# A change to a kernel

A Trainium2 kernel in raw Bass. Each change is traced through the code before it is run; then its result is given, and at the end why.

## The inputs

From the reference program:

~~~python
kernel_name = 'mk_hybrid_d1_jaxref_r4_18c4ee'
~~~

The reference program's inputs, by name, type and shape:

~~~text
L0_attn_a_x: float32 [16, 512, 256]
L0_attn_a_Wq: float32 [256, 256]
L0_attn_a_Wk: float32 [256, 256]
L0_attn_a_Wv: float32 [256, 256]
L0_attn_a_Wo: float32 [256, 256]
L0_attn_b_Wq: float32 [256, 256]
L0_attn_b_bq: float32 [256]
L0_attn_b_Wk: float32 [256, 256]
L0_attn_b_bk: float32 [256]
L0_attn_b_Wv: float32 [256, 256]
L0_attn_b_bv: float32 [256]
L0_attn_b_Wf: float32 [16, 256]
L0_attn_b_bf: float32 [16]
L0_attn_b_Wo: float32 [256, 256]
L0_attn_b_bo: float32 [256]
L0_ffn_router_w: float32 [64, 256]
L0_ffn_w_gate: float32 [64, 256, 192]
L0_ffn_w_up: float32 [64, 256, 192]
L0_ffn_w_down: float32 [64, 192, 256]
L0_ffn_ws_gate_up: float32 [256, 384]
L0_ffn_ws_down: float32 [192, 256]
~~~

## The kernel

This version passes the check below. Parts that the changes do not touch are left out, as marked.

~~~python
import numpy as np
def wait(eng, sem, value):
    if not isinstance(value, int) or value > 0:
        eng.wait_ge(sem, value)
def passed_by(eng, passed):
    eng.sem_inc(passed, 1)
def walk(eng, total, trip, look_back, stages):
    deepest = max(lag for lag, _ in stages)
    lead = trip * -(-(deepest + look_back) // trip)
    def step(s, k, peeled):
        for lag, stage in stages:
            if not peeled or 0 <= s - lag < total:
# ... lines 13 to 22 left out
def attention_project(nc, dram, x_in, wq, wk, wv, const, ahead):
# ... lines 24 to 28 left out
    P, D, H, DK = 128, 256, 16, 16
    TPB, TRIP = 4, 8
    S = TPB * P
    SEQS = 16
    TILES = SEQS * TPB
    HALF = DK // 2
    with ExitStack() as ctx:
        def sb(name, shape, dt=fp32):
            return ctx.enter_context(nc.sbuf_tensor("a1_" + name, shape, dt))
        def pb(name, shape, dt=fp32):
            return ctx.enter_context(nc.psum_tensor("a1_" + name, shape, dt))
# ... lines 40 to 62 left out
        ps_x = pb("ps_x", [P, 2, P])
# ... lines 64 to 66 left out
        const_in, w_turned, w_copied, setup = sem("const_in"), sem("w_turned"), sem("w_copied"), sem("setup")
        x_loaded = [sem(f"x_loaded{k}") for k in range(TRIP)]
        stats_done, mv_done, ve_done, rstd_done, xn_done = (sem(n) for n in ("stats_done", "mv_done", "ve_done", "rstd_done", "xn_done"))
        x_turned, xnT_done, qk_projected, v_projected, v_copied = (sem(n) for n in ("x_turned", "xnT_done", "qk_projected", "v_projected", "v_copied"))
# ... lines 71 to 77 left out
        def _(sp):
# ... lines 79 to 87 left out
            def store_v(n, k):
                if k % TPB == TPB - 1:
                    sp.wait_ge(v_copied, n + 1)
                    first = (n - TPB + 1) * P
# ... lines 92 to 126 left out
        def _(dve):
# ... lines 128 to 147 left out
            def rotate(n, k):
# ... lines 149 to 153 left out
                heads = ps_qk[u][:].rearrange("p (h d) -> p h d", d=DK)
# ... lines 155 to 170 left out
        def _(act):
            for held, source in ahead:
                act.dma_start(held, source).then_inc(ahead_loaded, 16)
            def evacuate_x(n, k):
                j, u = k % TPB, k % 2
                act.wait_ge(x_turned, n + 1)
                wait(act, v_projected, n - 1)
                nc.scalar.activation(xnT[:, u], ps_x[:], ACT.Copy).then_inc(xnT_done, 1)
# ... lines 179 to 197 left out
        def _(pe):
# ... lines 199 to 205 left out
            def turn_x(n, k):
                j, u = k % TPB, k % 2
                pe.wait_ge(xn_done, n + 1)
                wait(pe, xnT_done, n)
                for c in range(2):
                    last = nc.tensor.transpose(ps_x[:, c, :], xn[:, j, c * P:(c + 1) * P], ident[:])
                last.then_inc(x_turned, 1)
# ... lines 213 to 231 left out
def attention_mix(nc, dram, x_in, x_out, const):
# ... lines 233 to 237 left out
    P, D, H, DK, S = 128, 256, 16, 16, 512
    SEQS, QT = 16, S // P
# ... lines 240 to 245 left out
    HALF = H // 2
    VW = 2 * DK
    L_TURN, L_MSPLIT, L_S, L_PV, L_OCOPY, L_OTURN, L_ONORM = 1, 2, 12, 17, 18, 19, 20
    L_ATT = L_ONORM + 1
    with ExitStack() as ctx:
        def sb(name, shape, dt=fp32):
            return ctx.enter_context(nc.sbuf_tensor("a2_" + name, shape, dt))
        def pb(name, shape, dt=fp32):
            return ctx.enter_context(nc.psum_tensor("a2_" + name, shape, dt))
# ... lines 255 to 287 left out
        class Head:
# ... lines 289 to 291 left out
            def count(self, per_period, extra):
                return self.base * per_period + extra
        def uses(step, first, period=PERIOD):
# ... lines 295 to 320 left out
        def _(sp):
            def load_qk(b, u, f):
                wait(sp, s_ready, 2 * (H * (b - 2) + HALF * (f + 1)))
                heads = slice(f * HALF, (f + 1) * HALF)
                for tiles, parts_of, half in ((qs, Q_PARTS, 0), (ks, K_PARTS, 2)):
                    for slot, part in enumerate(parts_of):
                        src = dram["parts"][b, 4 * part + half + f].rearrange("(h d) t -> d h t", d=DK)
                        sp.dma_start(tiles[u][slot * DK:(slot + 1) * DK, heads, :], src).then_inc(qk_loaded[u][f], 16)
            def load_m(b, u, f):
                wait(sp, m_low, 2 * b + f + 1)
                wait(sp, m_high, 2 * b + f + 1)
                heads = slice(f * HALF, (f + 1) * HALF)
                for part in range(2):
                    sp.dma_start(qs[u][K_MAX + part:K_MAX + part + 1, heads, :], m_parts[:, f, part, :]).then_inc(m_loaded[f], 16)
# ... lines 335 to 356 left out
        def _(pool):
# ... lines 358 to 375 left out
            def store(b, u):
                for q in range(2):
                    pool.wait_ge(added, 2 * b + q + 1)
                    pool.dma_start(x_out[bass.ds(b * S + q * 2 * P, 2 * P), :].rearrange("(t p) d -> p t d", p=P), xo[:, q]).then_inc(stored[q], 16)
# ... lines 380 to 383 left out
        def _(pe):
# ... lines 385 to 390 left out
            def max_products(t):
                def stage(n, step):
# ... lines 393 to 395 left out
                    wait(pe, max_done, n.count(QT * PERIOD, QT * n.k + t - 1))
# ... lines 397 to 399 left out
            def turn_max(n, step):
                if n.h % HALF != HALF - 1:
                    return
                pe.wait_ge(max_done, n.count(QT * PERIOD, QT * (n.k + 1)))
# ... lines 404 to 408 left out
            def scores(half):
                def stage(n, step):
# ... lines 411 to 413 left out
                    if h % HALF == 0 and half == 0:
                        pe.wait_ge(m_loaded[h // HALF], n.count(64, 32 * (n.k // H + 1)))
                    wait(pe, exp_done, n.count(2 * PERIOD, 2 * n.k + half - 1))
# ... lines 417 to 422 left out
            def mix_values(first):
                def stage(n, step):
                    if (n.h % 4 == 0) != first:
# ... lines 426 to 428 left out
                    if t == 0:
                        pe.wait_ge(exp_done, n.count(2 * PERIOD, 2 * n.k + 8))
                        wait(pe, o_copied, n.count(PERIOD // 4, group))
                        if n.h == 0:
                            pe.wait_ge(va_done, n.count(2, n.k // H + 1))
# ... lines 434 to 439 left out
            def turn_output(n, step):
# ... lines 441 to 443 left out
                pe.wait_ge(o_copied, n.count(PERIOD // 4, group + 1))
# ... lines 445 to 448 left out
            def turn_att(q):
                def stage(n, step):
                    if n.h != H - 1:
                        return
                    pe.wait_ge(o_normed, n.count(PERIOD // 4, n.k // 4 + 1))
# ... lines 454 to 459 left out
            def project(q):
                def stage(n, step):
                    if n.h != H - 1:
                        return
                    pe.wait_ge(attT_done, n.count(4, 2 * (n.k // H) + q + 1))
# ... lines 465 to 476 left out
        def _(dve):
# ... lines 478 to 482 left out
            def maxima(half):
                def stage(n, step):
                    for t in (2 * half, 2 * half + 1):
                        dve.wait_ge(max_ready, n.count(QT * PERIOD, QT * n.k + t + 1))
                        nc.vector.tensor_reduce(row_max[:, n.u, t, n.h:n.h + 1], ps_m[t % 2][:], AX.X, ALU.max).then_inc(max_done, 1)
                return stage
            def low_max(n, step):
# ... lines 490 to 492 left out
                dve.wait_ge(m_high, n.count(4, n.k // HALF + 1))
                nc.vector.scalar_tensor_tensor(m_parts[:, f, 1, :], ps_w[0:HALF].rearrange("p a b -> p (a b)"), -1.0, m_parts[:, f, 0, :],
                                               ALU.mult, ALU.subtract).then_inc(m_low, 1)
            def normalise(n, step):
# ... lines 497 to 499 left out
                dve.wait_ge(o_turned, n.count(PERIOD // 4, group + 1))
                heads = ps_w[:].rearrange("p t (j w) -> p t j w", w=VW)
                nc.vector.reciprocal(rden[:, group % 2], heads[:, :, :, DK]).then_inc(rden_done, 1)
                dve.wait_ge(rden_done, n.count(PERIOD // 4, group + 1))
                h0 = n.h - 3
                dst = att[:, n.u, :, h0 * DK:(h0 + 4) * DK].rearrange("p t (j d) -> p t j d", d=DK)
                over = rden[:, group % 2].rearrange("p t (j o) -> p t j o", o=1).to_broadcast([P, QT, 4, DK])
                nc.vector.tensor_tensor(dst, heads[:, :, :, 0:DK], over, ALU.mult).then_inc(o_normed, 1)
            def residual(q):
                def stage(n, step):
                    if n.h != H - 1:
                        return
                    dve.wait_ge(projected, n.count(4, 2 * (n.k // H) + q + 1))
                    if q == 0:
                        dve.wait_ge(xr_loaded[n.u], n.count(16, 16 * (n.k // PERIOD + 1)))
                    wait(dve, stored[q], n.count(32, 16 * (n.k // H)))
                    out = ps_w[:].rearrange("p a b -> p (a b)").rearrange("p (t d) -> p t d", d=D)
                    nc.vector.tensor_tensor(xo[:, q], out, xr[n.u][:, 2 * q:2 * q + 2, :], ALU.add).then_inc(added, 1)
# ... lines 518 to 521 left out
        def _(act):
            def high_max(n, step):
# ... lines 524 to 526 left out
                act.wait_ge(m_turned, n.count(4, n.k // HALF + 1))
                wait(act, m_loaded[f], n.count(64, 32 * (n.k // H)))
                nc.scalar.activation(m_parts[:, f, 0, :], ps_w[0:HALF].rearrange("p a b -> p (a b)"), ACT.Copy, scale=-1.0).then_inc(m_high, 1)
            def exponentials(n, step):
                group = n.k // 4
                if n.h % 4 == 0:
                    wait(act, pv_done, n.count(PERIOD, n.k - 4))
                for half in range(2):
                    act.wait_ge(s_ready, n.count(2 * PERIOD, 2 * n.k + half + 1))
                    nc.scalar.activation(probs[:, group % 2, n.h % 4, 2 * half:2 * half + 2, :], ps_s[half][:], ACT.Exp,
                                         scale=DK ** -0.5).then_inc(exp_done, 1)
            def copy_output(n, step):
# ... lines 539 to 541 left out
                act.wait_ge(pv_done, n.count(PERIOD, n.k + 1))
                wait(act, o_turned, n.count(PERIOD // 4, group - 1))
                nc.scalar.activation(o_sb[:, group % 2, :], ps_o[:], ACT.Copy).then_inc(o_copied, 1)
            def copy_att(q):
                def stage(n, step):
                    if n.h != H - 1:
                        return
                    act.wait_ge(att_turned, n.count(4, 2 * (n.k // H) + q + 1))
                    nc.scalar.activation(attT[:, q], ps_w[:], ACT.Copy).then_inc(attT_done, 1)
                return stage
            walk_heads(act, [(L_MSPLIT, high_max), (A_TURN[0] - H + 2, copy_att(0)), (A_TURN[1] - H + 2, copy_att(1)), (L_OCOPY, copy_output),
                       (L_S, exponentials)])
def moe_front(nc, tag, dram, x_in, x_out, const):
    from concourse import mybir
    from contextlib import ExitStack
    fp32, bf16 = mybir.dt.float32, mybir.dt.bfloat16
    ALU, ACT, AX = mybir.AluOpType, mybir.ActivationFunctionType, mybir.AxisListType
    P, D, T, E, SF, CAP = 128, 256, 8192, 64, 192, 128
    SR = SF - P
# ... lines 561 to 566 stand in the diff
    slots, slots_f = const["slots"], const["slots_f"]
    L_NORM, L_LOGITS, L_GATE = 1, 2, 3
    EARLY = ROUNDS // 2
    COUNTED = ROUNDS + L_GATE
    ASSIGN = [COUNTED + k // 2 for k in range(GROUPS)]
    def shared_at(r):
        return 2 * r + 2 if r < EARLY else r + EARLY + 2
    STEPS = shared_at(ROUNDS - 1) + 3
    with ExitStack() as ctx:
        def sb(name, shape, dt=fp32):
            return ctx.enter_context(nc.sbuf_tensor(f"{tag}f_" + name, shape, dt))
        def pb(name, shape, dt=fp32):
            return ctx.enter_context(nc.psum_tensor(f"{tag}f_" + name, shape, dt))
        def sem(name):
            return nc.alloc_semaphore(f"{tag}f_" + name)
        w_gu, w_d = const["ws_gate_up_sb"], const["ws_down_sb"]
        ident, rw_rows, spare_row = const["ident_sb"], const["rw_rows"], const["spare_row_sb"]
        rwT = sb("rwT", [P, 2, E])
        minus_half = sb("minus_half", [P, 1])
        eps = sb("eps", [P, 1])
        zeros = sb("zeros", [P, D + E])
        along = sb("along", [P, P])
        up_to = sb("up_to", [P, P], bf16)
        past = sb("past", [P, P], bf16)
        ones = sb("ones", [E, 1], bf16)
        later_tiles = sb("later_tiles", [P, 2 * E], bf16)
        x = sb("x", [P, XB, TPR, D])
        stats = sb("stats", [P, 2, TPR, 6])
        mean_var = sb("mean_var", [P, 2, TPR, 2])
# ... lines 596 to 609 stand in the diff
        count = sb("count", [P, E])
        number = sb("number", [P, E])
        empty = sb("empty", [P, E])
        act_g = sb("act_g", [P, 2, 2, S])
        hT = sb("hT", [P, 2, 2, S])
        xr = sb("xr", [P, 2, TPR, D])
# ... lines 616 to 622 stand in the diff
        x_loaded = [sem(f"x_loaded{k}") for k in range(XB)]
        xr_loaded = [sem(f"xr_loaded{k}") for k in range(2)]
        row_stored = [sem(f"row_stored{k}") for k in range(RB)]
        stored = [sem(f"stored{k}") for k in range(2)]
        (stats_done, mv_done, ve_done, rstd_done, xn_done, x_was_turned, x_kept, logits_ready, top8_done, logit_done, exp_done, chosen_done,
         picked_done, total_done, recip_done, gate_done, counted) = (sem(n) for n in (
             "stats_done", "mv_done", "ve_done", "rstd_done", "xn_done", "x_was_turned", "x_kept", "logits_ready", "top8_done", "logit_done",
             "exp_done", "chosen_done", "picked_done", "total_done", "recip_done", "gate_done", "counted"))
        (reached_done, rise_ready, rise_done, tiles_counted, place_ready, below_done, number_done, empty_done, slots_done) = (sem(n) for n in (
            "reached_done", "rise_ready", "rise_done", "tiles_counted", "place_ready", "below_done", "number_done", "empty_done", "slots_done"))
        gated, silu_done, h_done, down_done, down_copied, added = (sem(n) for n in (
            "gated", "silu_done", "h_done", "down_done", "down_copied", "added"))
        block = ctx.enter_context(nc.Block())
        def rounds_of(t, r):
            return t[r * S:(r + 1) * S, :].rearrange("(t p) d -> p t d", p=P)
        def in_turn(stages):
            for s in range(STEPS):
                for at, stage, items in stages:
                    for i in range(items):
                        if at(i) == s:
                            stage(i)
        @block.sync
        def _(sp):
            def load(s):
                wait(sp, xn_done, TPR * (s - XB + 1))
# ... lines 648 to 659 left out
            sp.wait_ge(setup, 3)
            sp.dma_start(dram["rows"][T:T + P, :], zeros[:]).then_inc(pad_stored, 16)
            in_turn([(lambda i: i, lambda i: load(i + XB - 1), ROUNDS - XB + 1), (shared_at, load_residual, ROUNDS),
                     (lambda i: i + L_GATE, store_rows, ROUNDS), (lambda r: shared_at(r) + 1, store, ROUNDS)])
            sp.wait_ge(pad_stored, 16)
            for k in range(RB):
                sp.wait_ge(row_stored[k], 16 * ROUNDS // RB)
            for k in range(2):
                sp.wait_ge(stored[k], 16 * ROUNDS // 2)
        @block.gpsimd
        def _(pool):
            nc.gpsimd.memset(minus_half[:], -0.5).then_inc(setup, 1)
# ... lines 672 to 681 stand in the diff
                                        ALU.add).then_inc(ve_done, 1)
                pool.wait_ge(ve_done, s + 1)
                wait(pool, xn_done, TPR * (s - 1))
                nc.gpsimd.tensor_tensor(rstd[:, s % 2], var_eps[:, s % 2], minus_half[:].rearrange("p (t o) -> p t o", o=1).to_broadcast([P, TPR, 1]),
                                        ALU.pow).then_inc(rstd_done, 1)
            def gates(s):
                pool.wait_ge(recip_done, s + 1)
                wait(pool, row_stored[s % RB], 16 * (s // RB))
                nc.gpsimd.tensor_tensor(row[:, s % RB, :, D:], picked[:, s % 2], total[:, s % 2].to_broadcast([P, TPR, E]), ALU.mult).then_inc(gate_done, 1)
            def add(r):
                pool.wait_ge(xr_loaded[r % 2], 16 * (r // 2 + 1))
                for q in range(2):
                    half = xo[:, r % 2, 2 * q:2 * q + 2, :]
                    pool.wait_ge(down_copied, 2 * r + q + 1)
                    nc.gpsimd.tensor_tensor(half, half, xr[:, r % 2, 2 * q:2 * q + 2, :], ALU.add).then_inc(added, 1)
            in_turn([(lambda i: i, inverse_deviation, ROUNDS), (lambda i: i + L_GATE, gates, ROUNDS), (lambda r: shared_at(r) + 1, add, ROUNDS)])
        @block.vector
        def _(dve):
            dve.wait_ge(w_turned, 1)
            nc.vector.tensor_copy(rwT[:], ps_x[:, :, 0:E]).then_inc(w_copied, 1)
            dve.wait_ge(w_turned, 2)
            nc.vector.tensor_copy(along[:], ps_l[:, 0:P]).then_inc(w_copied, 1)
            dve.wait_ge(w_copied, 2)
            nc.vector.tensor_scalar(up_to[:], along[:], spare_row[:], None, ALU.is_ge).then_inc(w_copied, 1)
            nc.vector.tensor_scalar(past[:], along[:], spare_row[:], None, ALU.is_lt).then_inc(w_copied, 1)
            def statistics(s):
                dve.wait_ge(x_loaded[s % XB], 16 * (s // XB + 1))
                for t in range(TPR):
                    nc.vector.bn_stats(stats[:, s % 2, t, :], x[:, s % XB, t, :]).then_inc(stats_done, 1)
            def aggregate(s):
                wait(dve, rstd_done, s - 1)
                wait(dve, xn_done, TPR * (s - 1))
                for t in range(TPR):
                    dve.wait_ge(stats_done, TPR * s + t + 1)
                    nc.vector.bn_aggr(mean_var[:, s % 2, t, :], stats[:, s % 2, t, :]).then_inc(mv_done, 1)
            def normalise(s):
# ... lines 718 to 720 left out
                for t in range(TPR):
                    nc.vector.tensor_scalar(row[:, s % RB, t, 0:D], x[:, s % XB, t, :], mean_var[:, s % 2, t, 0:1], rstd[:, s % 2, t],
                                            ALU.subtract, ALU.mult).then_inc(xn_done, 1)
            def eight_largest(s):
                dve.wait_ge(logits_ready, s + 1)
                for t in range(TPR):
                    nc.vector.max(top8[:, s % 2, t, :], ps_l[:, t * E:(t + 1) * E]).then_inc(top8_done, 1)
            def mark(s):
                for t in range(TPR):
                    dve.wait_ge(top8_done, TPR * s + t + 1)
                    nc.vector.match_replace(marked[:, s % 2, t, :], top8[:, s % 2, t, :], ps_l[:, t * E:(t + 1) * E], MARK)
            def shift(s):
                wait(dve, exp_done, s - 1)
                nc.vector.tensor_tensor(logit[:, s % 2], ps_l[:, 0:TPR * E].rearrange("p (t e) -> p t e", e=E),
# ... lines 735 to 741 stand in the diff
                nc.vector.scalar_tensor_tensor(picked[:, s % 2], marked[:, s % 2], MARK / 2, expd[:, s % 2], ALU.is_lt, ALU.mult).then_inc(picked_done, 1)
                dve.wait_ge(picked_done, s + 1)
                nc.vector.tensor_reduce(total[:, s % 2], picked[:, s % 2], AX.X, ALU.add).then_inc(total_done, 1)
                dve.wait_ge(total_done, s + 1)
                nc.vector.reciprocal(total[:, s % 2], total[:, s % 2]).then_inc(recip_done, 1)
            def hidden(r):
                wait(dve, down_done, 2 * (r - 1))
                dve.wait_ge(silu_done, 2 * r + 1)
                dve.wait_ge(gated, 3 * r + 2)
                nc.vector.tensor_tensor(hT[:, r % 2, 0, :], act_g[:, r % 2, 0, :], ps_h[1][:], ALU.mult).then_inc(h_done, 1)
                dve.wait_ge(silu_done, 2 * r + 2)
                nc.vector.tensor_tensor(hT[0:SR, r % 2, 1, :], act_g[0:SR, r % 2, 1, :], ps_h[2][SR:P, :], ALU.mult).then_inc(h_done, 1)
            def reach(k):
# ... lines 755 to 767 stand in the diff
            in_turn([(lambda i: i + L_NORM, normalise, ROUNDS), (lambda i: i + L_LOGITS, eight_largest, ROUNDS), (lambda i: i + L_LOGITS, mark, ROUNDS),
                     (lambda i: i + L_LOGITS, shift, ROUNDS), (lambda i: i + L_LOGITS, choose, ROUNDS), (lambda i: i, statistics, ROUNDS),
                     (lambda i: i, aggregate, ROUNDS), (lambda k: COUNTED, reach, GROUPS), (even, count_below, GROUPS),
# ... lines 771 to 777 stand in the diff
            for out in (slots, slots_f):
                nc.vector.scalar_tensor_tensor(out[:], number[:], float(-P), empty[:], ALU.add, ALU.add).then_inc(slots_done, 1)
            dve.wait_ge(slots_done, 2)
        @block.scalar
        def _(act):
# ... lines 783 to 789 stand in the diff
                act.wait_ge(logit_done, s + 1)
                wait(act, picked_done, s - 1)
                nc.scalar.activation(expd[:, s % 2], logit[:, s % 2], ACT.Exp).then_inc(exp_done, 1)
            def silu(r):
                wait(act, h_done, 2 * (r - 1))
                act.wait_ge(gated, 3 * r + 1)
                nc.scalar.activation(act_g[:, r % 2, 0, :], ps_h[0][:], ACT.Silu).then_inc(silu_done, 1)
                act.wait_ge(gated, 3 * r + 3)
                nc.scalar.activation(act_g[0:SR, r % 2, 1, :], ps_h[2][0:SR, :], ACT.Silu).then_inc(silu_done, 1)
            def copy_down(r):
                wait(act, stored[r % 2], 16 * (r // 2))
                for q in range(2):
                    act.wait_ge(down_done, 2 * r + q + 1)
                    nc.scalar.activation(xo[:, r % 2, 2 * q:2 * q + 2, :], ps_d[q][:], ACT.Copy).then_inc(down_copied, 1)
            def copy_rise(k):
                act.wait_ge(rise_ready, k + 1)
                wait(act, place_ready, k - 1)
                nc.scalar.activation(rise[:, k % 2], ps_x[0:E].rearrange("p c t -> p (c t)"), ACT.Copy).then_inc(rise_done, 1)
            in_turn([(lambda i: i + L_NORM, keep(0), ROUNDS), (lambda i: i + L_NORM, keep(1), ROUNDS), (lambda k: ASSIGN[k], copy_rise, GROUPS),
                     (lambda r: shared_at(r) + 1, copy_down, ROUNDS), (lambda i: i + L_LOGITS, exponential, ROUNDS), (shared_at, silu, ROUNDS)])
        @block.tensor
        def _(pe):
            for c in range(2):
                last = nc.tensor.transpose(ps_x[:, c, 0:E], rw_rows[:, c * P:(c + 1) * P], ident[0:E, 0:E])
# ... lines 814 to 820 stand in the diff
                    wait(pe, x_kept, 2 * s + q)
                    for t in range(2):
                        for c in range(2):
                            last = nc.tensor.transpose(ps_x[:, c, t * P:(t + 1) * P], row[:, s % RB, 2 * q + t, c * P:(c + 1) * P], ident[:])
                    last.then_inc(x_was_turned, 1)
                return stage
            def logits(s):
# ... lines 828 to 834 stand in the diff
            def count_tiles(s):
# ... lines 836 to 842 stand in the diff
                def stage(r):
                    if i == 0:
                        pe.wait_ge(x_kept, 2 * (r + 1))
                        wait(pe, silu_done, 2 * (r - 1) + 1)
# ... lines 847 to 853 stand in the diff
                def stage(r):
                    pe.wait_ge(h_done, 2 * (r + 1))
                    wait(pe, down_copied, 2 * (r - 1) + q + 1)
# ... lines 857 to 863 stand in the diff
                wait(pe, rise_done, k)
                pe.wait_ge(x_kept, 2 * ROUNDS)
# ... lines 866 to 895 stand in the diff
    from contextlib import ExitStack
    fp32, u32 = mybir.dt.float32, mybir.dt.uint32
    ALU, ACT = mybir.AluOpType, mybir.ActivationFunctionType
    P, D, T, E, F = 128, 256, 8192, 64, 192
    PAIRS, C = E // 2, 2
    FH = F // C
    WB, XB, YB, DB = 8, 8, 4, 6
    slots, slots_f = const["slots"], const["slots_f"]
    L_SAME, L_TURN, L_GU, L_TURN_H, L_DOWN, L_SCATTER = 2, 3, 4, 5, 6, 7
    with ExitStack() as ctx:
        def sb(name, shape, dt=fp32):
            return ctx.enter_context(nc.sbuf_tensor(f"{tag}e_" + name, shape, dt))
        def pb(name, shape, dt=fp32):
            return ctx.enter_context(nc.psum_tensor(f"{tag}e_" + name, shape, dt))
        def sem(name):
            return nc.alloc_semaphore(f"{tag}e_" + name)
        ident, spare_row = const["ident_sb"], const["spare_row_sb"]
        w_gu = sb("w_gu", [P, WB, 2, 2, C, F])
        w_d = sb("w_d", [FH, WB, 2, C, D])
        last_rows = sb("last_rows", [P, 1])
        aside = sb("aside", [P, E])
        same = sb("same", [P, DB, P])
# ... lines 918 to 923 left out
        hT = sb("hT", [FH, 2, 2, C, P])
        y = sb("y", [P, YB, 2, D])
        ps_r = pb("ps_r", [P, P])
        ps_x = pb("ps_x", [P, 2, C, P])
        ps_h = [pb(f"ps_h{j}", [P, 2, F]) for j in range(2)]
        ps_t = pb("ps_t", [P, 2, C, P])
        ps_y = [pb(f"ps_y{u}", [P, 2, D]) for u in range(2)]
        w_loaded = [sem(f"w_loaded{k}") for k in range(WB)]
        gathered = [sem(f"gathered{k}") for k in range(XB)]
        (rows_done, aside_done, spread_0, same_done, slots_1_done, x_turned, xT_done, h_ready, silu_done, h_done, h_turned, hT_done, y1_ready,
         y1_done, y0_ready, y0_done, scattered) = (sem(n) for n in (
             "rows_done", "aside_done", "spread_0", "same_done", "slots_1_done", "x_turned", "xT_done", "h_ready", "silu_done", "h_done",
             "h_turned", "hT_done", "y1_ready", "y1_done", "y0_ready", "y0_done", "scattered"))
        block = ctx.enter_context(nc.Block())
        def in_turn(stages):
            for s in range(PAIRS + max(lag for lag, _ in stages)):
                for lag, stage in stages:
                    if 0 <= s - lag < PAIRS:
                        stage(s - lag)
        @block.sync
        def _(sp):
            def load(i):
                k = i % WB
                wait(sp, y0_ready, i - WB + 1)
                for m, w in enumerate((w_gate, w_up)):
                    sp.dma_start(w_gu[:, k, :, m], w[2 * i:2 * i + 2].rearrange("e (p c) f -> p e c f", c=C)).then_inc(w_loaded[k], 16)
                sp.dma_start(w_d[:, k], w_down[2 * i:2 * i + 2].rearrange("e (p c) d -> p e c d", c=C)).then_inc(w_loaded[k], 16)
            in_turn([(0, load)])
        @block.gpsimd
        def _(pool):
# ... lines 954 to 959 left out
            def scatter(i):
# ... lines 961 to 964 left out
                for j, index in ((1, slots_1[:, i:i + 1]), (0, slots[:, 2 * i:2 * i + 1])):
                    pool.indirect_dma_start(x_out[:, :], bass.IndirectOffsetOnAxis(index, 0), y[:, i % YB, j, :], None,
                                            compute_op=ALU.add).then_inc(scattered, 16)
            in_turn([(L_SCATTER, scatter), (0, gather)])
            pool.wait_ge(scattered, 32 * PAIRS)
        @block.tensor
        def _(pe):
            def spread_first(i):
                wait(pe, same_done, i)
                nc.tensor.matmul(ps_r[:], slots_f[:, 2 * i:2 * i + 1].to_broadcast([P, P]), ident[:], start=True, stop=True).then_inc(spread_0, 1)
            def turn(i):
                pe.wait_ge(gathered[i % XB], 32 * (i // XB + 1))
                wait(pe, xT_done, i)
                for j in range(2):
                    for c in range(C):
                        last = nc.tensor.transpose(ps_x[:, j, c, :], xg[:, i % XB, j, c:D:C], ident[:])
                last.then_inc(x_turned, 1)
            def gate_up(j):
                def stage(i):
                    if j == 0:
                        pe.wait_ge(w_loaded[i % WB], 48 * (i // WB + 1))
                        pe.wait_ge(xT_done, i + 1)
                    wait(pe, h_done, 2 * (i - 1) + j + 1)
                    for c in range(C):
                        last = nc.tensor.matmul(ps_h[j][:], xgT[:, i % 2, j, c, :], w_gu[:, i % WB, j, :, c, :], start=c == 0, stop=c == C - 1)
                    last.then_inc(h_ready, 1)
                return stage
# ... lines 992 to 998 left out
            def down_second(i):
                pe.wait_ge(hT_done, i + 1)
                wait(pe, y0_done, i - 1)
                for c in range(C):
                    last = nc.tensor.matmul(ps_y[i % 2][:, 1, :], hT[:, i % 2, 1, c, :], w_d[:, i % WB, 1, c, :], start=c == 0, stop=c == C - 1)
                last.then_inc(y1_ready, 1)
            def down_first(i):
                pe.wait_ge(y1_done, i + 1)
                pe.wait_ge(same_done, i + 1)
                for c in range(C):
                    nc.tensor.matmul(ps_y[i % 2][:, 0, :], hT[:, i % 2, 0, c, :], w_d[:, i % WB, 0, c, :], start=c == 0, stop=False)
                nc.tensor.matmul(ps_y[i % 2][:, 0, :], same[:, i % DB, :], y[:, i % YB, 1, :], start=False, stop=True).then_inc(y0_ready, 1)
            in_turn([(L_DOWN, down_second), (L_TURN, turn), (L_GU, gate_up(0)), (L_DOWN, down_first), (L_GU, gate_up(1)), (L_TURN_H, turn_h),
                     (L_SAME, spread_first)])
        @block.scalar
        def _(act):
            def copy_x(i):
                act.wait_ge(x_turned, i + 1)
                wait(act, h_ready, 2 * (i - 1))
                nc.scalar.activation(xgT[:, i % 2], ps_x[:], ACT.Copy).then_inc(xT_done, 1)
            def silu(j):
                def stage(i):
                    act.wait_ge(h_ready, 2 * i + j + 1)
                    wait(act, h_done, 2 * (i - 2) + j + 1)
                    nc.scalar.activation(act_g[:, i % 2, j, :], ps_h[j][:, 0, :], ACT.Silu).then_inc(silu_done, 1)
                return stage
            def copy_h(i):
                act.wait_ge(h_turned, i + 1)
                wait(act, y0_ready, i - 1)
                nc.scalar.activation(hT[:, i % 2], ps_t[0:FH], ACT.Copy).then_inc(hT_done, 1)
# ... lines 1029 to 1032 left out
            in_turn([(L_DOWN, copy_second), (L_TURN, copy_x), (L_GU, silu(0)), (L_GU, silu(1)), (L_TURN_H, copy_h)])
        @block.vector
        def _(dve):
            nc.vector.tensor_scalar(last_rows[:], spare_row[:], float(T), None, ALU.add).then_inc(rows_done, 1)
            dve.wait_ge(rows_done, 1)
            nc.vector.tensor_scalar(aside[:], slots_f[:], -1.0, last_rows[:], ALU.mult, ALU.add).then_inc(aside_done, 1)
            dve.wait_ge(aside_done, 1)
            def compare(i):
                dve.wait_ge(spread_0, i + 1)
                wait(dve, y0_ready, i - DB + 1)
                nc.vector.tensor_scalar(same[:, i % DB, :], ps_r[:], slots_f[:, 2 * i + 1:2 * i + 2], None, ALU.is_equal, ALU.add,
                                        accum_out=repeated[:, i:i + 1]).then_inc(same_done, 1)
            def set_aside(i):
                dve.wait_ge(same_done, i + 1)
                nc.vector.scalar_tensor_tensor(slots_1[:, i:i + 1], aside[:, 2 * i + 1:2 * i + 2], repeated[:, i:i + 1], slots_f[:, 2 * i + 1:2 * i + 2],
                                               ALU.mult, ALU.add).then_inc(slots_1_done, 1)
            def hidden(j):
                def stage(i):
# ... lines 1051 to 1053 left out
                    nc.vector.scalar_tensor_tensor(h[:, i % 2, j, :], act_g[:, i % 2, j, :], xg[:, i % XB, j, D + e:D + e + 1], ps_h[j][:, 1, :],
                                                   ALU.mult, ALU.mult).then_inc(h_done, 1)
# ... lines 1056 to 1061 left out
def forget_attention(nc, x_in, x_out, const):
# ... lines 1063 to 1067 left out
    P, D, H, DK, B = 128, 256, 16, 16, 8
    STEPS, COLS, GROUPS = 16, 8, 64
    SG = 4
    VB = 12
    VW = 2 * DK
# ... lines 1073 to 1077 left out
    L_NORM, L_TURN, L_VF, L_LOGS, L_FEED, L_PHI, L_UPTO, L_EXPAND, L_S, L_PV, L_OUT, L_ADD = 1, 2, 3, 4, 6, 7, 8, 10, 11, 12, 13, 14
    def place(h):
        return h % 8 // PAIR * 4 + h // 8 * PAIR + h % PAIR
    with ExitStack() as ctx:
        def sb(name, shape, dt=fp32):
            return ctx.enter_context(nc.sbuf_tensor("b_" + name, shape, dt))
        def pb(name, shape, dt=fp32):
            return ctx.enter_context(nc.psum_tensor("b_" + name, shape, dt))
# ... lines 1086 to 1141 left out
        setup, masks_done, w_turned, w_copied = (sem(n) for n in ("setup", "masks_done", "w_turned", "w_copied"))
# ... lines 1143 to 1154 left out
        def in_turn(stages):
            for s in range(GROUPS + max(lag for lag, _ in stages)):
                for lag, stage in stages:
                    if 0 <= s - lag < GROUPS:
                        stage(s - lag)
        @block.sync
        def _(sp):
# ... lines 1162 to 1168 left out
            for k in range(B):
                sp.wait_ge(stored[k], 16 * GROUPS // B)
        @block.gpsimd
        def _(pool):
            nc.gpsimd.memset(minus_half[:], -0.5).then_inc(setup, 1)
            nc.gpsimd.memset(eps[:], 1e-5).then_inc(setup, 1)
            nc.gpsimd.memset(v_aug[:], 0.0).then_inc(setup, 1)
            pool.wait_ge(setup, 3)
            nc.gpsimd.memset(v_aug[:, :, :, DK:DK + 1], 1.0).then_inc(setup, 1)
            def inverse_deviation(n):
                pool.wait_ge(mv_done, n + 1)
                nc.gpsimd.tensor_tensor(var_eps[:, n % 2], mean_var[:, n % 4, 1:2], eps[:], ALU.add).then_inc(ve_done, 1)
# ... lines 1181 to 1183 left out
            def log_gates(n):
                pool.wait_ge(log_done, n // SG + 1)
                wait(pool, sums_ready, n - 1)
                nc.gpsimd.tensor_tensor(log_upto[:, n % 2], log_f[:, n // SG % 2, n % SG, :].rearrange("p (h o) -> p h o", o=1).to_broadcast([P, H, STEPS]),
                                        upto[:].rearrange("p (o t) -> p o t", o=1).to_broadcast([P, H, STEPS]), ALU.mult).then_inc(upto_done, 1)
            def expand(r):
                def stage(n):
# ... lines 1191 to 1193 left out
                    heads = slice(4 * r, 4 * r + 4)
                    nc.gpsimd.tensor_tensor(spread[:, n % 2, heads].rearrange("p h t c -> p (h t) c"),
                                            decay[:, n % 3, heads].rearrange("p h (t o) -> p (h t) o", o=1).to_broadcast([P, 4 * STEPS, COLS]),
                                            own[:].rearrange("p (o t) -> p o t", o=1).to_broadcast([P, 4, P]), ALU.mult).then_inc(spread_done, 1)
# ... lines 1198 to 1201 left out
        def _(dve):
            nc.vector.tensor_reduce(odd_even[:], head_rows[:].rearrange("p (i j) -> p j i", j=PAIR), AX.X, ALU.add).then_inc(masks_done, 1)
            nc.vector.tensor_reduce(den_row[:], ident[:, DK:P:VW], AX.X, ALU.add).then_inc(masks_done, 1)
            nc.vector.tensor_reduce(first_row[:], ident[:, 0:32 * TERMS:32], AX.X, ALU.add).then_inc(masks_done, 1)
            nc.vector.tensor_scalar(minus_b[:], b_qk[:], -1.0, None, ALU.mult).then_inc(masks_done, 1)
            nc.vector.tensor_scalar(plus_one[:], b_qk[:], 1.0, None, ALU.add).then_inc(masks_done, 1)
# ... lines 1208 to 1212 left out
            nc.vector.tensor_scalar(den_eps[:], den_row[:], 1e-6, None, ALU.mult).then_inc(masks_done, 1)
            nc.vector.tensor_scalar(no_exp[:], odd_even[:], -NO_EXP, NO_EXP, ALU.mult, ALU.add).then_inc(masks_done, 1)
            nc.vector.tensor_scalar(far[:], odd_even[:], -FAR, FAR, ALU.mult, ALU.add).then_inc(masks_done, 1)
            nc.vector.tensor_copy(first_rows[:], first_row[:].to_broadcast([P, P])).then_inc(masks_done, 1)
            nc.vector.tensor_copy(b_terms[:], b_rest[:]).then_inc(masks_done, 1)
            dve.wait_ge(masks_done, 13)
            for half in range(HALVES):
                nc.vector.tensor_scalar(q_plus_one[:, half, :], far[:], plus_one[:, half:half + 1], None, ALU.add).then_inc(masks_done, 1)
# ... lines 1221 to 1244 left out
            def normalise(n):
                dve.wait_ge(rstd_done, n + 1)
                wait(dve, x_turned, n - 3)
                nc.vector.tensor_scalar(xn[:, n % 4, :], xt[:, n % HOLD, :], mean_var[:, n % 4, 0:1], rstd[:, n % 4],
                                        ALU.subtract, ALU.mult).then_inc(xn_done, 1)
            def negative_gates(n):
                if n % SG == SG - 1:
# ... lines 1252 to 1255 left out
                    nc.vector.scalar_tensor_tensor(abs_f[:, u], low_f[:, u], 2.0, z_f[:, u], ALU.mult, ALU.subtract).then_inc(abs_done, 1)
# ... lines 1257 to 1275 left out
            def weigh(r):
                def stage(n):
# ... lines 1278 to 1281 left out
                    heads = slice(4 * r, 4 * r + 4)
# ... lines 1283 to 1293 left out
            def add(n):
# ... lines 1295 to 1349 left out
        def _(pe):
# ... lines 1351 to 1362 left out
            def project_values(n):
                sg, at = n // SG, n % SG * P
# ... lines 1365 to 1370 left out
            def turn_x(n):
                pe.wait_ge(xn_done, n + 1)
                wait(pe, f_copied, n + L_TURN - L_VF + 1)
                wait(pe, xnT_done, n)
                wait(pe, decay_done, n + L_TURN - L_UPTO)
                for c in range(2):
                    last = nc.tensor.transpose(ps_a[:, c * P:(c + 1) * P], xn[:, n % 4, c * P:(c + 1) * P], ident[:])
                last.then_inc(x_turned, 1)
# ... lines 1379 to 1429 left out
def held_constants(nc, ctx, a):
    from concourse import mybir
    fp32 = mybir.dt.float32
    P, D, E, SF, STEPS = 128, 256, 64, 192, 16
# ... lines 1434 to 1442 left out
    gate_up = hold("ws_gate_up_sb", [P, 2, 3, P])
# ... lines 1444 to 1448 left out
    down = hold("ws_down_sb", [P, 2, D])
# ... lines 1450 to 1459 left out
    for name, parts in (("b_vf", "vf"), ("b_o", "o")):
        tile, at = hold(name, [P, sum(a["L0_attn_b_b" + m].shape[0] for m in parts)]), 0
# ... lines 1462 to 1469 left out
def program(nc, a):
# ... lines 1471 to 1473 left out
    P, D, T, E, SEQS, S = 128, 256, 8192, 64, 16, 512
# ... lines 1475 to 1502 left out
def constants():
    P, S, DK, T = 128, 512, 16, 8192
# ... lines 1505 to 1528 left out
    data = {name: np.ascontiguousarray(inputs[name]) for name in _INS}
# ... lines 1530 to 1539 left out
~~~

## The check

Each version is built for the chip and then run in the instruction-level simulator with its race detector on. The run must end, and the outputs must be finite and agree with the reference within bounds. A version can fail by a data race, a semaphore race, a deadlock, NaN or inf, wrong values, a read of memory that it has not written, or a refusal by the build. The simulator fills memory that was never written with NaN and refuses most reads of bytes that still belong to an earlier tile.

## Change 1, to the kernel above

~~~diff
--- before.py
+++ after.py
@@ -561,6 +561,7 @@
     TILES, TPR = T // P, 4
     ROUNDS, S = TILES // TPR, TPR * P
     XB, RB = 3, 4
+    XT = 10
     MARK = -1e30
     GROUP = 4
     GROUPS = E // GROUP
@@ -596,14 +597,14 @@
         var_eps = sb("var_eps", [P, 2, TPR, 1])
         rstd = sb("rstd", [P, 2, TPR, 1])
         row = sb("row", [P, RB, TPR, D + E])
-        x_turned = sb("x_turned", [P, 2, T])
+        x_turned = sb("x_turned", [P, 2, XT * S])
         top8 = sb("top8", [P, 2, TPR, 8])
         marked = sb("marked", [P, 2, TPR, E])
         logit = sb("logit", [P, 2, TPR, E])
         expd = sb("expd", [P, 2, TPR, E])
         picked = sb("picked", [P, 2, TPR, E])
         total = sb("total", [P, 2, TPR, 1])
-        chosen = sb("chosen", [P, 1 + TILES, E], bf16)
+        chosen = sb("chosen", [P, E, 1 + TILES], bf16)
         reached = sb("reached", [E, E, CAP], bf16)
         rise = sb("rise", [E, 2, GROUP, P], bf16)
         below = sb("below", [P, 2, P])
@@ -616,7 +617,7 @@
         xo = sb("xo", [P, 2, TPR, D])
         ps_x = pb("ps_x", [P, 2, 2 * P])
         ps_l = pb("ps_l", [P, TPR * P])
-        ps_c = pb("ps_c", [P, 4, E])
+        ps_c = pb("ps_c", [P, TPR * P])
         ps_h = [pb(f"ps_h{i}", [P, S]) for i in range(3)]
         ps_d = [pb(f"ps_d{q}", [P, 2, D]) for q in range(2)]
         setup, w_turned, w_copied, pad_stored = (sem(n) for n in ("setup", "w_turned", "w_copied", "pad_stored"))
@@ -672,10 +673,14 @@
             nc.gpsimd.memset(eps[:], 1e-5).then_inc(setup, 1)
             nc.gpsimd.memset(zeros[:], 0.0).then_inc(setup, 1)
             nc.gpsimd.memset(ones[:], 1.0).then_inc(setup, 1)
-            nc.gpsimd.memset(chosen[:, 0, :], 0.0).then_inc(setup, 1)
+            nc.gpsimd.memset(chosen[:, :, 0:1], 0.0).then_inc(setup, 1)
             nc.gpsimd.memset(later_tiles[:, 0:E], 0.0).then_inc(setup, 1)
             nc.gpsimd.memset(later_tiles[:, E:2 * E], 1.0).then_inc(setup, 1)
             pool.wait_ge(setup, 7)
+            nc.gpsimd.memset(hT[SR:P, :, 1, :], 0.0).then_inc(setup, 1)
+            pool.wait_ge(setup, 8)
+            nc.gpsimd.memset(w_d[SR:P, 1, :], 0.0).then_inc(setup, 1)
+            pool.wait_ge(setup, 9)
             def inverse_deviation(s):
                 pool.wait_ge(mv_done, TPR * (s + 1))
                 nc.gpsimd.tensor_tensor(var_eps[:, s % 2], mean_var[:, s % 2, :, 1:2], eps[:].rearrange("p (t o) -> p t o", o=1).to_broadcast([P, TPR, 1]),
@@ -735,7 +740,7 @@
                                         top8[:, s % 2, :, 0:1].to_broadcast([P, TPR, E]), ALU.subtract).then_inc(logit_done, 1)
             def choose(s):
                 dve.wait_ge(logit_done, s + 1)
-                nc.vector.tensor_scalar(chosen[:, 1 + TPR * s:1 + TPR * (s + 1), :], marked[:, s % 2], MARK / 2, None, ALU.is_lt).then_inc(chosen_done, 1)
+                nc.vector.tensor_scalar(chosen[:, :, 1 + TPR * s:1 + TPR * (s + 1)], marked[:, s % 2].rearrange("p t e -> p e t"), MARK / 2, None, ALU.is_lt).then_inc(chosen_done, 1)
             def pick(s):
                 dve.wait_ge(exp_done, s + 1)
                 wait(dve, gate_done, s - 1)
@@ -755,13 +760,13 @@
                 dve.wait_ge(counted, 1)
                 heads = slice(GROUP * k, GROUP * (k + 1))
                 nc.vector.tensor_tensor(reached[:, heads, :], along[0:E, :].rearrange("p (o s) -> p o s", o=1).to_broadcast([E, GROUP, CAP]),
-                                        ps_c[0:E, 0, heads].rearrange("p (e o) -> p e o", o=1).to_broadcast([E, GROUP, CAP]), ALU.is_ge).then_inc(reached_done, 1)
+                                        ps_c[0:E, heads].rearrange("p (e o) -> p e o", o=1).to_broadcast([E, GROUP, CAP]), ALU.is_ge).then_inc(reached_done, 1)
             def count_below(k):
                 dve.wait_ge(place_ready, k + 1)
                 for j in range(GROUP):
                     e = GROUP * k + j
                     wait(dve, below_done, e - 1)
-                    nc.vector.tensor_scalar(below[:, e % 2, :], ps_l[:, j * P:(j + 1) * P], spare_row[:], None, ALU.is_le, ALU.add,
+                    nc.vector.tensor_scalar(below[:, e % 2, :], (ps_l, ps_c)[k % 2][:, j * P:(j + 1) * P], spare_row[:], None, ALU.is_le, ALU.add,
                                             accum_out=count[:, e:e + 1]).then_inc(below_done, 1)
             even = lambda k: ASSIGN[k] if k % 2 == 0 else -1
             odd = lambda k: ASSIGN[k] if k % 2 else -1
@@ -771,7 +776,7 @@
                      (lambda i: i + L_GATE, pick, ROUNDS), (shared_at, hidden, ROUNDS), (odd, count_below, GROUPS)])
             dve.wait_ge(below_done, E)
             dve.wait_ge(tiles_counted, 1)
-            nc.vector.scalar_tensor_tensor(number[:], ps_c[:, 1, :], float(P), count[:], ALU.mult, ALU.add).then_inc(number_done, 1)
+            nc.vector.scalar_tensor_tensor(number[:], ps_x[:, 0, 0:E], float(P), count[:], ALU.mult, ALU.add).then_inc(number_done, 1)
             dve.wait_ge(number_done, 1)
             nc.vector.tensor_scalar(empty[:], number[:], float(T + P) - 0.5, spare_row[:], ALU.is_gt, ALU.mult).then_inc(empty_done, 1)
             dve.wait_ge(empty_done, 1)
@@ -783,7 +788,8 @@
             def keep(q):
                 def stage(s):
                     act.wait_ge(x_was_turned, 2 * s + q + 1)
-                    first = (TPR * s + 2 * q) * P
+                    wait(act, gated, 3 * (s - XT + 1))
+                    first = (TPR * (s % XT) + 2 * q) * P
                     nc.scalar.activation(x_turned[:, :, first:first + 2 * P], ps_x[:], ACT.Copy).then_inc(x_kept, 1)
                 return stage
             def exponential(s):
@@ -814,7 +820,7 @@
             last.then_inc(w_turned, 1)
             nc.tensor.matmul(ps_l[:, 0:P], spare_row[:].to_broadcast([P, P]), ident[:], start=True, stop=True).then_inc(w_turned, 1)
             pe.wait_ge(w_copied, 4)
-            pe.wait_ge(setup, 7)
+            pe.wait_ge(setup, 9)
             def turn_x(q):
                 def stage(s):
                     pe.wait_ge(xn_done, TPR * s + 2 * q + 2)
@@ -828,7 +834,7 @@
                 pe.wait_ge(x_kept, 2 * (s + 1))
                 wait(pe, logit_done, s)
                 for t in range(TPR):
-                    at = (TPR * s + t) * P
+                    at = (TPR * (s % XT) + t) * P
                     for c in range(2):
                         last = nc.tensor.matmul(ps_l[:, t * E:(t + 1) * E], x_turned[:, c, at:at + P], rwT[:, c, :], start=c == 0, stop=c == 1)
                 last.then_inc(logits_ready, 1)
@@ -836,7 +842,7 @@
                 pe.wait_ge(chosen_done, s + 1)
                 for t in range(TPR):
                     n = TPR * s + t
-                    last = nc.tensor.matmul(ps_c[0:E, 0, :], later_tiles[:, E - 1 - n:2 * E - 1 - n], chosen[:, 1 + n, :], start=n == 0, stop=n == TILES - 1)
+                    last = nc.tensor.matmul(ps_c[0:E, 0:E], later_tiles[:, E - 1 - n:2 * E - 1 - n], chosen[:, :, 1 + n], start=n == 0, stop=n == TILES - 1)
                 if s == ROUNDS - 1:
                     last.then_inc(counted, 1)
             def gate_up(i):
@@ -847,7 +853,7 @@
                     else:
                         wait(pe, h_done, 2 * (r - 1) + i)
                     for c in range(2):
-                        last = nc.tensor.matmul(ps_h[i][:], w_gu[:, c, i, :], x_turned[:, c, r * S:(r + 1) * S], start=c == 0, stop=c == 1)
+                        last = nc.tensor.matmul(ps_h[i][:], w_gu[:, c, i, :], x_turned[:, c, r % XT * S:(r % XT + 1) * S], start=c == 0, stop=c == 1)
                     last.then_inc(gated, 1)
                 return stage
             def down(q):
@@ -857,7 +863,7 @@
                     for t in range(2):
                         at = (2 * q + t) * P
                         nc.tensor.matmul(ps_d[q][:, t, :], hT[:, r % 2, 0, at:at + P], w_d[:, 0, :], start=True, stop=False)
-                        last = nc.tensor.matmul(ps_d[q][:, t, :], hT[0:SR, r % 2, 1, at:at + P], w_d[0:SR, 1, :], start=False, stop=True)
+                        last = nc.tensor.matmul(ps_d[q][:, t, :], hT[:, r % 2, 1, at:at + P], w_d[:, 1, :], start=False, stop=True)
                     last.then_inc(down_done, 1)
                 return stage
             def climb(k):
@@ -866,30 +872,29 @@
                 for j in range(GROUP):
                     e = GROUP * k + j
                     out = ps_x[0:E].rearrange("p c t -> p (c t)")[:, j * P:(j + 1) * P]
-                    nc.tensor.matmul(out, chosen[:, 1:1 + TILES, e], up_to[:], start=True, stop=False)
-                    last = nc.tensor.matmul(out, chosen[:, 0:TILES, e], past[:], start=False, stop=True)
+                    nc.tensor.matmul(out, chosen[:, e, 1:1 + TILES], up_to[:], start=True, stop=False)
+                    last = nc.tensor.matmul(out, chosen[:, e, 0:TILES], past[:], start=False, stop=True)
                 last.then_inc(rise_ready, 1)
             def find_place(k):
                 pe.wait_ge(rise_done, k + 1)
-                pe.wait_ge(reached_done, k + 1)
-                wait(pe, below_done, GROUP * k)
+                pe.wait_ge(reached_done, GROUPS)
+                wait(pe, below_done, GROUP * (k - 1))
                 for j in range(GROUP):
                     e = GROUP * k + j
-                    last = nc.tensor.matmul(ps_l[:, j * P:(j + 1) * P], reached[:, e, :], rise[:, k % 2, j, :], start=True, stop=True)
+                    last = nc.tensor.matmul((ps_l, ps_c)[k % 2][:, j * P:(j + 1) * P], reached[:, e, :], rise[:, k % 2, j, :], start=True, stop=True)
                 last.then_inc(place_ready, 1)
             def count_reached(k):
-                pe.wait_ge(reached_done, GROUPS)
+                pe.wait_ge(rise_done, GROUPS)
                 for e in range(E):
-                    last = nc.tensor.matmul(ps_c[:, 1, e:e + 1], reached[:, e, :], ones[:], start=True, stop=True)
+                    last = nc.tensor.matmul(ps_x[:, 0, e:e + 1], reached[:, e, :], ones[:], start=True, stop=True)
                 last.then_inc(tiles_counted, 1)
             even = lambda k: ASSIGN[k] if k % 2 == 0 else -1
             odd = lambda k: ASSIGN[k] if k % 2 else -1
             down_at = lambda r: shared_at(r) + 1
-            in_turn([(lambda i: i + L_LOGITS, logits, ROUNDS), (even, climb, GROUPS), (down_at, down(0), ROUNDS), (lambda i: i + L_GATE, count_tiles, ROUNDS),
-                     (even, find_place, GROUPS), (odd, climb, GROUPS), (down_at, down(1), ROUNDS),
-                     (lambda i: i + L_NORM, turn_x(0), ROUNDS), (shared_at, gate_up(0), ROUNDS), (odd, find_place, GROUPS),
-                     (lambda i: i + L_NORM, turn_x(1), ROUNDS),
-                     (shared_at, gate_up(1), ROUNDS), (shared_at, gate_up(2), ROUNDS), (lambda i: COUNTED + 1, count_reached, 1)])
+            in_turn([(lambda i: i + L_LOGITS, logits, ROUNDS), (lambda i: i + L_NORM, turn_x(0), ROUNDS), (even, climb, GROUPS),
+                     (down_at, down(0), ROUNDS), (shared_at, gate_up(0), ROUNDS), (lambda i: i + L_NORM, turn_x(1), ROUNDS), (even, find_place, GROUPS),
+                     (odd, climb, GROUPS), (down_at, down(1), ROUNDS), (shared_at, gate_up(1), ROUNDS), (odd, find_place, GROUPS),
+                     (shared_at, gate_up(2), ROUNDS), (lambda i: i + L_GATE, count_tiles, ROUNDS), (lambda i: STEPS - 1, count_reached, 1)])
 def moe_experts(nc, tag, dram, x_out, w_gate, w_up, w_down, const):
     import concourse.bass as bass
     from concourse import mybir
~~~

### Trace

1. Hunks in order.
- `XT = 10`; `x_turned` becomes `[P, 2, XT * S]`, `chosen` becomes `[P, E, 1 + TILES]`, `ps_c` becomes `[P, TPR * P]`.
- Pool: memset of `chosen[:, :, 0:1]`, new memsets of `hT[SR:P, :, 1, :]` and `w_d[SR:P, 1, :]`, `setup` reaches 9.
- DVE: `choose` writes transposed; `reach` reads `ps_c[0:E, heads]`; `count_below` alternates `ps_l`/`ps_c`; `number` reads `ps_x[:, 0, 0:E]`.
- ACT: `keep` waits on `gated` and indexes `s % XT`.
- PE: waits `setup` 9; `logits`, `gate_up` use the ring; `count_tiles`, `climb` use the new `chosen`; `down` contracts over 128 rows; `find_place` alternates banks and changes two waits; `count_reached` moves to `ps_x`, waits `rise_done`, runs at `STEPS - 1`; the PE stage list is reordered.

2. Sizes. `x_turned` falls from 65536 to 40960 bytes per partition. `chosen` is 64·65·2 = 8320 bytes both ways. PSUM: `ps_x` 2048 bytes, `ps_l` 2048, `ps_c` now 512·4 = 2048, three `ps_h`, two `ps_d`: eight banks, each output within one bank. Space closes.

3. Ring of `x_turned`. Is a slot overwritten before its readers finish? Readers of round r are `logits(r)` at step r+2 and `gate_up(r)` at `shared_at(r)` = 2r+2 for r<8. `keep(10)` waits `gated >= 3`, which is `gate_up(2)` of round 0. `logits(0)` is also in step 2 but first in the list, so it precedes; matmuls complete in program order, as the Trainium skill's TensorE page states. For s=12 the value is 9, `gate_up(2)` of round 2 at step 6, after `logits(2)` at step 4. For s=15 it is 18, round 5 at PE step 12, while `keep(15)` is at ACT step 16. Highest `first` is (4·9+2)·128 = 4864, ending at 5120, in bounds. Rounds 6 to 15 are never overwritten: slots 6–9 hold 6–9, slots 0–5 hold 10–15. `gate_up(0)` waits `x_kept >= 2(r+1)`, so round 10 reads slot 0 after its refill. `gated` has one incrementing engine. The wait sits behind PE work of earlier steps only, so no cycle comes from it.

4. `chosen`. `choose(s)` writes `[P, 64, 4]` from `marked` rearranged to `p e t`, the same shape. `count_tiles` reads column 1+n with step 65: for n=0 column 1, for n=63 column 64. `climb` takes `[e, 1:65]` and `[e, 0:64]`, 64 columns each; column 0 comes from the memset, covered by `pe.wait_ge(setup, 9)`. An offset such as 65e+1 is a multiple of the 2-byte element, as the SBUF page requires. `choose(1)` can run beside `count_tiles(0)`; columns 5–8 against 1–4 are different bytes, though interleaved. The pool's column 0 is ordered before DVE anyway, since `logits` stands behind `setup` 9. For `climb`, the PE has passed `chosen_done >= 16` in `count_tiles(15)` at step 18, and `climb(0)` is at 19.

5. `down` over 128 rows. Could rows 64–127 carry NaN or old values? `hT[SR:P, :, 1, :]` zeroes both ring slots, all S columns; of `hT[:, :, 1, :]`, `hidden` writes only `hT[0:SR, r % 2, 1, :]`, disjoint. `w_d[SR:P, 1, :]` is zeroed on all D columns. PE waits 9, so both precede every `down`. The added products are 0·0. Both operands start at partition 0 with 128 partitions, and SBUF memsets are legal on GpSimd. The loader of `ws_down_sb` is left out; there are only 192 rows, and `w_d[0:SR, 1, :]` was the read part.

6. `ps_c` as second placement bank. `count_tiles` accumulates in columns 0:64 with start at n=0 only; nothing else starts a group in that bank until `find_place(1)`. That stage waits `reached_done >= GROUPS`, after all 16 DVE reads by `reach`. The sum is not destroyed. `find_place(0)` writes `ps_l`: the last readers `mark(15)` and `shift(15)` precede `choose(15)`, which waits `logit_done >= 16`, and `chosen_done >= 16` reached the PE.

7. Reuse distance. `find_place(2)` writes `ps_l` and waits `below_done >= 4`, all of `count_below(0)`. `find_place(3)` writes `ps_c` at `below_done >= 8`, all of `count_below(1)`. For k=15 the value is 56, the end of `count_below(13)`. DVE runs groups 0,1,2,… in order (even, then odd each step). DVE reading one bank while PE writes the other is no collision. `rise[k % 2]` is still held by `place_ready >= k - 1`.

8. Could the reordered PE list deadlock? Step 18: `gate_up(8)`, then `count_tiles(15)` gives `counted`. Step 19: `climb(0)`; `down(0)` for r=8 needs `h_done` 18 from DVE step 18 and `down_copied` 15 from ACT step 17; `gate_up(0)` for r=9 needs `silu_done` 17; `find_place(0)` needs `rise_done` 1 and the reaches, whose `counted` is already given; `climb(1)` needs `rise_done` 1; `find_place(1)` needs `rise_done` 2. ACT does `copy_rise(0)`, `copy_rise(1)`, `copy_down(8)`, `silu(9)`; `copy_rise(1)` needs only `climb(1)`. `silu(9)` finally needs `gated` 30, after `find_place(1)`, which needs nothing from `silu(9)`. DVE `count_below(0)`, `hidden(9)`, `count_below(1)` then close. Step 20 has `find_place(3)` needing `below_done` 8 from DVE step 19. No cycle.

9. Early steps with `turn_x(0)` moved up. Step 2: `logits(0)` needs `x_kept` 2 from step 1; `turn_x(0)` for s=1 needs `xn_done` 6, first DVE stage of step 2. `turn_x(1)` stands behind `down(0)` and `gate_up(0)`, whose waits belong to earlier steps. ACT's `keep(1)` waits only for that. The lines of `normalise`'s waits are left out and unchanged.

10. `count_reached`. `shared_at(15)` = 25, `STEPS` = 28, so it runs at 27; `ASSIGN[15]` = 26. `rise_done >= 16` means ACT has read `ps_x` for the last climb. `reached` is covered by the earlier `reached_done >= 16`. Each single-column matmul starts and stops, so clearing bits harms nothing. `number` reads `ps_x[:, 0, 0:E]` after `tiles_counted >= 1`, one PSUM tensor input, `count` in SBUF.

11. Weighing: no fault follows from the printed lines. The riskiest new access is `keep` overwriting a ring slot of `x_turned`, closed by `wait(act, gated, 3 * (s - XT + 1))`; next is `find_place` into `ps_c`, closed by `pe.wait_ge(reached_done, GROUPS)`. Residual doubt lies in the interleaved writes of `chosen` and the unseen loader of `w_d`. The forecast is a pass.

Verdict before the run: it passes the check (chance of passing: 86 in 100).

### Result

The version passed the check.

## Why change 1 passed

A near version failed with a data race:

~~~text
RaceCondition: Serialization hazard (Pool instruction with Q7 core 4 writing SBUF partitions 64-79 then Pool instruction with Q7 core 0 writing SBUF partitions 64-79): the earlier instruction is Pool instruction #372 and engine Pool is only synchronized with Pool instructions through #365 when the current instruction issues; two Q7 cores both reading, or both writing, the same 16 SBUF partitions at the same time can corrupt data and hang the Pool engine (seen on trn2 hardware). Make the Pool engine wait for the earlier instruction's completion before it issues the current one.
Earlier instruction:
[cut]
~~~

From that version to this one:

~~~diff
--- before.py
+++ after.py
@@ -562,4 +562,5 @@
     ROUNDS, S = TILES // TPR, TPR * P
     XB, RB = 3, 4
+    XT = 10
     MARK = -1e30
     GROUP = 4
@@ -597,5 +598,5 @@
         rstd = sb("rstd", [P, 2, TPR, 1])
         row = sb("row", [P, RB, TPR, D + E])
-        x_turned = sb("x_turned", [P, 2, T])
+        x_turned = sb("x_turned", [P, 2, XT * S])
         top8 = sb("top8", [P, 2, TPR, 8])
         marked = sb("marked", [P, 2, TPR, E])
@@ -676,5 +677,7 @@
             nc.gpsimd.memset(later_tiles[:, 0:E], 0.0).then_inc(setup, 1)
             nc.gpsimd.memset(later_tiles[:, E:2 * E], 1.0).then_inc(setup, 1)
+            pool.wait_ge(setup, 7)
             nc.gpsimd.memset(hT[SR:P, :, 1, :], 0.0).then_inc(setup, 1)
+            pool.wait_ge(setup, 8)
             nc.gpsimd.memset(w_d[SR:P, 1, :], 0.0).then_inc(setup, 1)
             pool.wait_ge(setup, 9)
@@ -786,5 +789,6 @@
                 def stage(s):
                     act.wait_ge(x_was_turned, 2 * s + q + 1)
-                    first = (TPR * s + 2 * q) * P
+                    wait(act, gated, 3 * (s - XT + 1))
+                    first = (TPR * (s % XT) + 2 * q) * P
                     nc.scalar.activation(x_turned[:, :, first:first + 2 * P], ps_x[:], ACT.Copy).then_inc(x_kept, 1)
                 return stage
@@ -831,5 +835,5 @@
                 wait(pe, logit_done, s)
                 for t in range(TPR):
-                    at = (TPR * s + t) * P
+                    at = (TPR * (s % XT) + t) * P
                     for c in range(2):
                         last = nc.tensor.matmul(ps_l[:, t * E:(t + 1) * E], x_turned[:, c, at:at + P], rwT[:, c, :], start=c == 0, stop=c == 1)
@@ -850,5 +854,5 @@
                         wait(pe, h_done, 2 * (r - 1) + i)
                     for c in range(2):
-                        last = nc.tensor.matmul(ps_h[i][:], w_gu[:, c, i, :], x_turned[:, c, r * S:(r + 1) * S], start=c == 0, stop=c == 1)
+                        last = nc.tensor.matmul(ps_h[i][:], w_gu[:, c, i, :], x_turned[:, c, r % XT * S:(r % XT + 1) * S], start=c == 0, stop=c == 1)
                     last.then_inc(gated, 1)
                 return stage
~~~

The easiest place to break is on Pool, where `hT[SR:P, :, 1, :]` is zeroed directly after seven memsets whose operands start at partition 0. By the settled rule, a Pool instruction's Q7 cores are counted from its operand's start partition. For `later_tiles[:, E:2 * E]`, core 4 writes partitions 64-79. For `hT[SR:P, :, 1, :]` with SR = 64, core 0 writes the same partitions. The bytes differ, but the message forbids two cores both writing the same 16 partitions at once. The GPSIMD page adds that consecutive Pool instructions are no barrier between cores.

The near version issued the two memsets back to back. Its message reports exactly core 4 and then core 0 on partitions 64-79, with Pool synchronized only through #365. Instruction #372 is likely the `later_tiles[:, E:2 * E]` memset.

`pool.wait_ge(setup, 7)` removes this, because all seven earlier increments must arrive first. The `hT` and `w_d` memsets both start at partition 64, so each core keeps its partitions. The message does not show that `pool.wait_ge(setup, 8)` was needed. `pool.wait_ge(setup, 9)`, present in both versions, covers the return to start 0 in `inverse_deviation`. The `x_turned` ring is a separate change, held by `wait(act, gated, 3 * (s - XT + 1))`.

On a chip. No chip run of this version is shown, and a pass in the simulator leaves that open.

The trace in hindsight. The forecast was right. Steps 3 and 6 to 8 decided it for the ring, the second placement bank and the reordered PE list, and their numbers recount correctly. The real risk shown by the near run was missed. Step 5 checked the values and legality of the two new memsets but not their Pool neighbours, so `pool.wait_ge(setup, 7)` was never given as a reason, and step 11 ranked `keep` as riskiest. Step 5 rested partly on the left-out loader of `w_d`, and step 9 on left-out waits of `normalise`. The pass settles both for the simulator only, along with step 11's doubt about interleaved `chosen` writes.

To carry over. When a change adds a Pool compute instruction whose operand starts at another partition than its Pool neighbours', map the Q7 cores from each start partition and check for a completion wait at each switch, even if the tensors differ.
